# A change to a kernel

A Trainium2 kernel in Tile for eight cores. Each change is traced through the code before it is run; then its result is given, and at the end why.

## The inputs

From the reference program:

~~~python
kernel_name = 'mk_adj_preln_d2_adj_r2_c015ac'
~~~

The reference program's inputs, by name, type and shape, before any split over the cores:

~~~text
x: bfloat16 [64, 128, 512]
adj: bfloat16 [64, 128, 128]
L0_gnn_Wq: bfloat16 [512, 512]
L0_gnn_Wk: bfloat16 [512, 512]
L0_gnn_Wv: bfloat16 [512, 512]
L0_gnn_Wo: bfloat16 [512, 512]
L1_gnn_router_w: bfloat16 [512, 4]
L1_gnn_router_b: bfloat16 [4]
L1_gnn_expert_w: bfloat16 [4, 512, 512]
L1_gnn_bn_gamma: bfloat16 [4, 512]
L1_gnn_bn_beta: bfloat16 [4, 512]
~~~

## The kernel

This version passes the check below.

~~~python
import concourse.bass as bass
import concourse.tile as tile
from concourse import mybir
from concourse.libnrt import PhysicalAddress, get_dma_mask_from_physical
from concourse.masks import make_identity
AF = mybir.ActivationFunctionType
ALU = mybir.AluOpType
BF = mybir.dt.bfloat16
F32 = mybir.dt.float32
U32 = mybir.dt.uint32
NB = 8
D = 512
H = 16
SCALE = D ** (-0.5)
EPS = 1e-5
REC_LO, REC_HI = 1e-25, 1e12
ADJ_MAX = 20.0
def input_shard_spec():
    rows = ("core_a", "core_b", "hbm")
    return {"x": (rows, None, None), "adj": (rows, None, None)}
def _phys_of_rank(arm, rank):
    base = int(arm) - int(arm) % 8
    for pnc in range(8):
        pa = PhysicalAddress.from_phys((base + pnc) % 128, node_id=arm.node_id_4)
        if pa.to_logical() % 8 == rank:
            return pa
    raise AssertionError
def kernel(tc, ins, outs):
    nc = tc.nc
    x_d, adj_d = ins["x"], ins["adj"]
    out = outs[0]
    ew_d = ins["L1_gnn_expert_w"]
    with (
        tc.sbuf_pool(name="const", bufs=1) as cst,
        tc.sbuf_pool(name="work", bufs=2) as wk,
        tc.sbuf_pool(name="small", bufs=4) as sm,
        tc.psum_pool(name="ps", bufs=4) as pp,
        tc.psum_pool(name="pss", bufs=1) as pps,
    ):
        recv = cst.tile([72, D], F32, name="recv")
        land = cst.tile([128, 8, NB, D], BF, name="land")
        with tc.collective(
            replica_groups=[list(range(8))],
            shared_outs=[recv[:], land[:]],
            sems=9,
        ) as cc:
            _body(nc, tc, ins, x_d, adj_d, ew_d, out, cst, wk, sm, pp, pps, recv, land, cc)
def _body(nc, tc, ins, x_d, adj_d, ew_d, out, cst, wk, sm, pp, pps, recv, land, cc):
    ident = cst.tile([128, 128], BF, name="ident")
    make_identity(nc, ident[:])
    two = cst.tile([128, 128], BF, name="two")
    nc.vector.tensor_scalar(two[:], ident[:], 2.0, None, op0=ALU.mult)
    identf = cst.tile([128, 128], F32, name="identf")
    nc.vector.tensor_copy(identf[:], ident[:])
    onesc = cst.tile([128, 1], BF, name="onesc")
    nc.vector.memset(onesc[:], 1.0)
    mhalf = cst.tile([128, 2], F32, name="mhalf")
    nc.vector.memset(mhalf[:], -0.5)
    warm = cst.tile([128, D], BF, name="warm")
    nc.vector.memset(warm[:], 0.0)
    iota = cst.tile([128, 4], F32, name="iota")
    for e in range(4):
        nc.vector.memset(iota[:, e:e + 1], float(e))
    epst = cst.tile([128, 1], F32, name="epst")
    nc.vector.memset(epst[:], EPS)
    xs = cst.tile([128, NB, D], BF, name="xs")
    ads = cst.tile([128, NB, 128], BF, name="ads")
    wall = cst.tile([128, 4, 4, D], BF, name="wall")
    wslot = {"Wq": 0, "Wk": 1, "Wv": 2, "Wo": 3}
    def load_w(eng, k):
        eng.dma_start(out=wall[:, wslot[k]], in_=ins["L0_gnn_" + k].rearrange("(c p) f -> p c f", p=128))
    def load_expert(e):
        nc.sync.dma_start(out=wall[:, e], in_=ew_d[e].rearrange("(c p) k -> p c k", p=128))
    def load_x(b0, b1):
        nc.sync.dma_start(out=xs[:, b0:b1, :], in_=x_d[b0:b1].rearrange("b n d -> n b d"))
    def load_adj(b0, b1):
        nc.sync.dma_start(out=ads[:, b0:b1, :], in_=adj_d[b0:b1].rearrange("b n m -> n b m"))
    load_x(0, 1)
    load_w(nc.scalar, "Wq")
    load_adj(0, 1)
    load_w(nc.scalar, "Wk")
    load_x(1, 2)
    load_w(nc.sync, "Wv")
    load_adj(1, 4)
    load_w(nc.sync, "Wo")
    load_x(2, 4)
    load_adj(4, 8)
    load_x(4, 8)
    rwb = cst.tile([128, 4, 4], BF, name="rwb")
    nc.sync.dma_start(out=rwb[:], in_=ins["L1_gnn_router_w"].rearrange("(c p) e -> p c e", p=128))
    rb = cst.tile([128, 4], BF, name="rb")
    nc.sync.dma_start(out=rb[:], in_=ins["L1_gnn_router_b"][:].partition_broadcast(128))
    gbn = cst.tile([32, 128], BF, name="gbn")
    nc.sync.dma_start(out=gbn[0:16, :], in_=ins["L1_gnn_bn_gamma"].rearrange("e (c k) -> (e c) k", k=128))
    nc.sync.dma_start(out=gbn[16:32, :], in_=ins["L1_gnn_bn_beta"].rearrange("e (c k) -> (e c) k", k=128))
    wt = {}
    def prep_half(k, half):
        if half == 0:
            wt[k] = cst.tile([128, 4, D], BF, name="t" + k)
        ps = pp.tile([128, 2, D], BF, tag="mm", name="mm")
        for j in range(2):
            fc = half * 2 + j
            for dc in range(4):
                nc.tensor.transpose(ps[:, j, dc * 128:(dc + 1) * 128], wall[:, wslot[k], dc, fc * 128:(fc + 1) * 128], ident[:])
        return ps
    def prep_evac(k, half, ps, act=False):
        dst = wt[k][:, 2 * half:2 * half + 2, :]
        if act:
            nc.scalar.copy(dst, ps[:])
        else:
            nc.vector.tensor_copy(dst, ps[:])
    def prep_weight(k, act=()):
        for half in range(2):
            prep_evac(k, half, prep_half(k, half), half in act)
    vaug = cst.tile([128, NB, H, 33], BF, name="vaug")
    recs = cst.tile([128, NB, H], F32, name="recs")
    x1 = cst.tile([128, NB, D], F32, name="x1")
    outT = cst.tile([128, NB, 4, 128], BF, name="outT")
    stat = cst.tile([128, NB, 4, 6], F32, name="stat")
    oneh = cst.tile([128, NB, 4], F32, name="oneh")
    adT = cst.tile([128, NB, 128], BF, name="adT")
    eadT = cst.tile([128, NB, 128], BF, name="eadT")
    sc8 = cst.tile([128, NB + 1, 8], F32, name="sc8")
    idx = [cst.tile([128, 8], U32, name="idx%d" % b) for b in range(NB + 1)]
    tops = {}
    hTs, QTs, KTs, PTs, os_, h2s, pas, pys, ATs, wsels, xns, lnc, rhs_, adTs, rss, prs, phs, vps, pats = ({} for _ in range(19))
    def bank(r):
        return pps.tile([128, 4, 128], F32, tag="S%d" % r, name="S%d" % r)
    def key(b):
        return b if isinstance(b, int) else NB
    def at(t, b):
        if isinstance(b, int):
            return t[:, b]
        v = t[:, bass.ds(b, 1)]
        dims = "abcd"[: len(v.shape) - 2]
        return v.rearrange("p o %s -> p (o a) %s" % (" ".join(dims), " ".join(dims[1:])))
    def ln_stats(src, tag):
        st = sm.tile([128, 6], F32, tag="st" + tag, name="st" + tag)
        nc.vector.bn_stats(st[:], src)
        mv = sm.tile([128, 2], F32, tag="mv" + tag, name="mv" + tag)
        nc.vector.bn_aggr(mv[:], st[:])
        rs = sm.tile([128, 1], F32, tag="rs" + tag, name="rs" + tag)
        ve = sm.tile([128, 1], F32, tag="ve" + tag, name="ve" + tag)
        nc.vector.tensor_scalar(ve[:], mv[:, 1:2], EPS, None, op0=ALU.add)
        nc.gpsimd.tensor_tensor(out=rs[:], in0=ve[:], in1=mhalf[:, 0:1], op=ALU.pow)
        nb = sm.tile([128, 1], F32, tag="nb" + tag, name="nb" + tag)
        nc.gpsimd.tensor_scalar(nb[:], mv[:, 0:1], rs[:, 0:1], -1.0, op0=ALU.mult, op1=ALU.mult)
        return rs, nb
    def f_x(b):
        rs, nb = ln_stats(at(xs, b), "1")
        xn = xns[key(b)] = wk.tile([128, D], BF, tag="xn", name="xn")
        nc.gpsimd.tensor_scalar(xn[:], at(xs, b), rs[:, 0:1], nb[:, 0:1], op0=ALU.mult, op1=ALU.add)
    def f_ph(b):
        return pp.tile([128, 5, 128], BF, tag="mm", name="mm")
    def f_t(b, dve=False):
        first = isinstance(b, int)
        ph = phs.pop(key(b), None) or f_ph(b)
        if first:
            nc.tensor.transpose(ph[:, 4, :], ads[:, b, :], ident[:])
        for fc in range(4):
            nc.tensor.transpose(ph[:, fc, :], xns[key(b)][:, fc * 128:(fc + 1) * 128], ident[:])
        hT = hTs[key(b)] = wk.tile([128, 4, 128], BF, tag="hT", name="hT")
        if dve:
            nc.vector.tensor_scalar(hT[:], ph[:, 0:4, :], 0.0, None, op0=ALU.max)
        else:
            nc.scalar.activation(hT[:], ph[:, 0:4, :], AF.Relu)
        if first:
            phs[b] = ph
            if not dve:
                f_ead(b)
    def f_ead(b):
        nc.scalar.activation(eadT[:, b, :], phs[b][:, 4, :], AF.Exp, scale=2.0)
    def f_ad(b):
        nc.vector.tensor_copy(adT[:, b, :], phs[b][:, 4, :])
    def f_qk(b, qdve=False, which=("Wq", "Wk")):
        for w in which:
            dst = {"Wq": QTs, "Wk": KTs}[w]
            t = dst[key(b)] = wk.tile([128, 4, 128], BF, tag="t" + w, name="t" + w)
            ps = pp.tile([128, 4, 128], F32, tag="mm", name="mm")
            for dc in range(4):
                for fc in range(4):
                    nc.tensor.matmul(ps[:, dc, :], lhsT=wt[w][:, fc, dc * 128:(dc + 1) * 128], rhs=hTs[key(b)][:, fc, :], start=fc == 0, stop=fc == 3)
            if w == "Wq" and qdve:
                nc.vector.tensor_scalar(t[:], ps[:], SCALE, None, op0=ALU.mult)
            elif w == "Wq":
                nc.scalar.activation(t[:], ps[:], AF.Copy, scale=SCALE)
            else:
                nc.scalar.copy(t[:], ps[:])
    def f_v(b, evac=True):
        ps = pp.tile([128, D], F32, tag="mm", name="mm")
        for fc in range(4):
            nc.tensor.matmul(ps[:], lhsT=hTs[key(b)][:, fc, :], rhs=wt["Wv"][:, fc, :], start=fc == 0, stop=fc == 3)
        vps[key(b)] = ps
        if evac:
            f_ve(b)
    def f_ve(b):
        ps = vps[key(b)]
        slot = b if isinstance(b, int) else 0
        nc.scalar.copy(vaug[:, slot, :, 0:32], ps[:].rearrange("p (h d) -> p h d", h=H))
    def f_s(b, mid=None):
        QT, KT = QTs[b], KTs[b]
        S = [bank(r) for r in range(4)]
        PT = PTs[b] = wk.tile([128, 4, 4, 128], BF, tag="PT", name="PT")
        for c in range(4):
            for r in range(4):
                nc.tensor.matmul(S[r][:, c, :], lhsT=KT[32 * r:32 * r + 32, c, :], rhs=QT[32 * r:32 * r + 32, c, :], start=True, stop=True)
        for r in range(4):
            nc.scalar.activation(PT[:, r], S[r][:], AF.Exp)
            if r == 1 and mid is not None:
                mid()
    def f_p(b, cuts=(0, 2, 4), mid=None):
        PT = PTs[b]
        for r0, r1 in zip(cuts, cuts[1:]):
            v = PT[:, r0:r1].rearrange("p r c n -> p (r c) n")
            nc.vector.tensor_tensor(out=v, in0=v, in1=eadT[:, b, :].unsqueeze(1).to_broadcast([128, 4 * (r1 - r0), 128]), op=ALU.mult)
            if mid is not None and r0 == 0:
                mid()
        on(f_at, b - 1)
        for _ in tops.pop(b, ()):
            pass
    def f_pv(b):
        PT = PTs[b]
        o = os_[b] = wk.tile([128, 4, 4, 32], BF, tag="o", name="o")
        pss = []
        for half in range(2):
            ps = bank(half)[:].rearrange("p c n -> p (c n)")[:, 0:264].rearrange("p (i c d) -> p i c d", i=2, c=4)
            for i in range(2):
                for c in range(4):
                    r = 2 * half + i
                    nc.tensor.matmul(ps[:, i, c, :], lhsT=PT[:, r, c, :], rhs=vaug[:, b, 4 * c + r, :], start=True, stop=True)
            rc = recs[:, b, half * 8:half * 8 + 8]
            nc.vector.reciprocal(rc, ps[:, :, :, 32])
            pss.append((half, ps, rc))
        for half, ps, rc in pss:
            nc.vector.tensor_tensor(
                out=o[:].rearrange("p c r d -> p r c d")[:, 2 * half:2 * half + 2], in0=ps[:, :, :, 0:32],
                in1=rc.rearrange("p (i c) -> p i c", i=2).unsqueeze(3).to_broadcast([128, 2, 4, 32]), op=ALU.mult)
    def f_ot(b):
        po = pps.tile([128, 4, 128], BF, tag="S2", name="S2")
        of = os_[key(b)][:].rearrange("p c r d -> p (c r d)")
        for c in range(4):
            nc.tensor.transpose(po[:, c, :], of[:, c * 128:(c + 1) * 128], ident[:])
        oT = os_[key(b)] = wk.tile([128, 4, 128], BF, tag="oT", name="oT")
        nc.scalar.copy(oT[:], po[:])
    def f_wx(b):
        ps = pas[key(b)] = pp.tile([128, D], F32, tag="mm", name="mm")
        nc.tensor.matmul(ps[:], lhsT=ident[:], rhs=at(xs, b), start=True, stop=False)
    def f_ps(b):
        pas[key(b)] = pp.tile([128, D], F32, tag="mm", name="mm")
    def f_wo(b, wx=False):
        ps = pas[key(b)]
        for c in range(4):
            nc.tensor.matmul(ps[:], lhsT=os_[key(b)][:, c, :], rhs=wt["Wo"][:, c, :], start=c == 0 and not wx, stop=c == 3)
    def f_xa(b):
        nc.vector.tensor_tensor(out=at(x1, b), in0=pas[key(b)][:], in1=at(xs, b), op=ALU.add)
        pas[key(b)] = at(x1, b)
    def f_ln(b, b2=None):
        ps = pas[key(b)]
        k = key(b)
        st = sm.tile([128, 6], F32, tag="st2", name="st2")
        src = ps if b2 is not None else ps[:]
        nc.vector.bn_stats(st[:], src)
        top = f_top(b2) if b2 is not None and b2 >= 0 else iter(())
        next(top, None)
        mv = sm.tile([128, 2], F32, tag="mv2", name="mv2")
        nc.vector.bn_aggr(mv[:], st[:])
        next(top, None)
        ve = sm.tile([128, 1], F32, tag="ve2", name="ve2")
        nc.vector.tensor_scalar(ve[:], mv[:, 1:2], EPS, None, op0=ALU.add)
        nm = lnc[k] = sm.tile([128, 1], F32, tag="nm2", name="nm2")
        nc.vector.tensor_scalar(nm[:], mv[:, 0:1], -1.0, None, op0=ALU.mult)
        rs = rss[k] = sm.tile([128, 1], F32, tag="rs2", name="rs2")
        nc.gpsimd.tensor_tensor(out=rs[:], in0=ve[:], in1=mhalf[:, 0:1], op=ALU.pow)
        tops[b2 + 2 if b2 is not None else -1] = top
        rh = rhs_[k] = sm.tile([128, 1], BF, tag="rh2", name="rh2")
        nc.gpsimd.tensor_copy(rh[:], rs[:])
    def f_at(b):
        aT = adTs[key(b)] = wk.tile([128, 128], BF, tag="aT", name="aT")
        nc.vector.tensor_scalar(aT[:], at(adT, b), rss[key(b)][:, 0:1], None, op0=ALU.mult)
    def f_x1(b):
        nc.vector.tensor_copy(at(x1, b), pas[key(b)][:])
    def f_h2(b, sb=True):
        h2 = h2s[key(b)] = wk.tile([128, D], BF, tag="h2", name="h2")
        nc.scalar.activation(h2[:], at(x1, b) if sb else pas[key(b)][:], AF.Relu, bias=lnc[key(b)][:, 0:1])
    def f_pr(b):
        h2 = h2s[key(b)]
        pr = prs[key(b)] = pps.tile([128, 8], F32, tag="S3", name="S3")
        for fc in range(4):
            nc.tensor.matmul(pr[:, fc:fc + 1], lhsT=h2[:, fc * 128:(fc + 1) * 128], rhs=rhs_[key(b)][:], start=True, stop=True)
        mean = lnc[key(b)] = sm.tile([128, 2, 4], BF, tag="mean", name="mean")
        nc.vector.tensor_scalar(mean[:, 0], pr[:, 0:4], 1.0 / 128, None, op0=ALU.mult)
        nc.vector.scalar_tensor_tensor(mean[:, 1], pr[:, 0:4], 1.0 / 128, mean[:, 0], op0=ALU.mult, op1=ALU.subtract)
    def f_pat(b):
        pats[key(b)] = pp.tile([128, 4, 128], F32, tag="mm", name="mm")
    def f_pa(b):
        h2 = h2s[key(b)]
        if key(b) not in pats or not first(b):
            f_pat(b)
        pa = pats[key(b)]
        for fc in range(4):
            nc.tensor.matmul(pa[:, fc, :], lhsT=h2[:, fc * 128:(fc + 1) * 128], rhs=adTs[key(b)][:], start=True, stop=True)
        AT = ATs[key(b)] = wk.tile([128, 4, 128], BF, tag="AT", name="AT")
        nc.scalar.copy(AT[:], pa[:])
    def f_a2(b):
        k = key(b)
        mean = lnc[k]
        pq = prs[k]
        for j in range(2):
            for fc in range(4):
                nc.tensor.matmul(pq[:, 4:8], lhsT=mean[:, j, fc:fc + 1].to_broadcast([128, 128]), rhs=rwb[:, fc, :],
                                 start=j + fc == 0, stop=j + fc == 4)
    def f_sc(b):
        nc.vector.tensor_tensor(out=sc8[:, key(b), 0:4], in0=prs[key(b)][:, 4:8], in1=rb[:], op=ALU.add)
    def f_top(b):
        k = key(b)
        mx = sm.tile([128, 8], F32, tag="mx", name="mx")
        nc.vector.max(mx[:], sc8[:, k, :])
        yield
        nc.vector.max_index(idx[k][:], mx[:], sc8[:, k, :])
        yield
        idf = sm.tile([128, 1], F32, tag="idf", name="idf")
        nc.vector.tensor_copy(idf[:], idx[k][:, 0:1])
        yield
        nc.vector.tensor_scalar(at(oneh, b), iota[:], idf[:, 0:1], None, op0=ALU.is_equal)
    def f_topk(b):
        f_sc(b)
        for _ in f_top(b):
            pass
    def f_ld(b):
        wsels[key(b)] = nc.tensor.value_load(idx[key(b)][0:1, 0:1], min_val=0, max_val=3)
    def first(b):
        return isinstance(b, int)
    def expert_w(b, kc, fc):
        return wall[:, :, fc, kc * 128:(kc + 1) * 128][:, bass.ds(wsels[key(b)], 1), :].rearrange("p o k -> p (o k)")
    def f_py(b):
        pys[key(b)] = pp.tile([128, 4, 128], F32, tag="mm", name="mm")
    def f_y(b, kcs=(0, 1, 2, 3)):
        k = key(b)
        if kcs[0] == 0:
            if k not in pys or not first(b):
                f_py(b)
            if k not in wsels:
                f_ld(b)
        py = pys[k]
        for kc in kcs:
            for fc in range(4):
                nc.tensor.matmul(py[:, kc, :], lhsT=expert_w(b, kc, fc), rhs=ATs[k][:, fc, :], start=fc == 0, stop=fc == 3)
    def f_out(b):
        nc.scalar.copy(at(outT, b), pys[key(b)][:])
    def f_ys(b):
        st = at(stat, b)
        for kc in range(4):
            nc.vector.bn_stats(st[:, kc, :], pys[key(b)][:, kc, :])
    def f_acc(b, eng):
        sv = at(stat, b)
        S2 = sm.tile([128, 4, 2], F32, tag="S2", name="S2")
        sq = sm.tile([128, 4, 2], F32, tag="sq", name="sq")
        u = sm.tile([128, 4], F32, tag="su", name="su")
        pr = sm.tile([128, 4, 4, 2], F32, tag="spr", name="spr")
        pair = sv.rearrange("p c (h s) -> p c h s", h=2)[:, :, :, 1]
        eng.tensor_tensor(out=sq[:], in0=pair, in1=pair, op=ALU.mult)
        eng.tensor_tensor(out=u[:], in0=sv[:, :, 2], in1=sv[:, :, 5], op=ALU.add)
        eng.tensor_tensor(out=S2[:, :, 0], in0=sv[:, :, 1], in1=sv[:, :, 4], op=ALU.add)
        eng.tensor_tensor(out=sq[:, :, 0], in0=sq[:, :, 0], in1=sq[:, :, 1], op=ALU.add)
        if eng is nc.vector:
            eng.scalar_tensor_tensor(S2[:, :, 1], u[:], 1.0 / 64, sq[:, :, 0], op0=ALU.mult, op1=ALU.add)
        else:
            eng.tensor_scalar(u[:], u[:], 1.0 / 64, None, op0=ALU.mult)
            eng.tensor_tensor(out=S2[:, :, 1], in0=u[:], in1=sq[:, :, 0], op=ALU.add)
        eng.tensor_tensor(out=pr[:], in0=S2[:].unsqueeze(2).to_broadcast([128, 4, 4, 2]),
                          in1=at(oneh, b).unsqueeze(1).unsqueeze(3).to_broadcast([128, 4, 4, 2]), op=ALU.mult)
        pv = pay[:, :, 0:8]
        eng.tensor_tensor(out=pv, in0=pv, in1=pr[:].rearrange("p c e j -> p c (e j)"), op=ALU.add)
    def f_cnt():
        nc.vector.tensor_reduce(pay[:, :, 8], oneh[:].rearrange("p b e -> p e b"), axis=mybir.AxisListType.X, op=ALU.add)
    def on(f, b, *a):
        if 0 <= b < NB:
            f(b, *a)
    E = mybir.EngineType
    pay = cst.tile([128, 4, 9], F32, name="pay")
    gb = cst.tile([128, 2, 4, 4], F32, name="gb")
    sel = cst.tile([72, 9], F32, name="sel")
    okv = cst.tile([128, NB, H], F32, name="okv")
    okr = cst.tile([128, 2], BF, name="okr")
    okf = cst.tile([128, 4], F32, name="okf")
    okc = cst.tile([1, 2], U32, name="okc")
    X = mybir.AxisListType.X
    def check_bias(j):
        nc.vector.tensor_reduce(okf[:, 1 + j:2 + j], ads[:, 4 * j:4 * j + 4].rearrange("p b n -> p (b n)"), axis=X, op=ALU.max, apply_absolute_value=True)
    def check_sums():
        nc.vector.tensor_scalar(okv[:], recs[:], REC_LO, None, op0=ALU.is_ge)
        nc.vector.tensor_tensor(out=okf[:, 3:4], in0=okf[:, 1:2], in1=okf[:, 2:3], op=ALU.max)
        nc.vector.scalar_tensor_tensor(okv[:], recs[:], REC_HI, okv[:], op0=ALU.is_le, op1=ALU.mult)
        nc.vector.scalar_tensor_tensor(okv[:], recs[:], 1.0 / 128, okv[:], op0=ALU.not_equal, op1=ALU.mult)
        nc.vector.tensor_reduce(okf[:, 0:1], okv[:].rearrange("p b h -> p (b h)"), axis=X, op=ALU.min)
        nc.vector.scalar_tensor_tensor(okr[:, 0:1], okf[:, 3:4], ADJ_MAX, okf[:, 0:1], op0=ALU.is_le, op1=ALU.mult)
    rep = cst.tile([9, 8, 9], F32, name="rep")
    def prep_tail():
        pg = pp.tile([128, 32], BF, tag="mm", name="mm")
        nc.tensor.transpose(pg[:], gbn[:], ident[0:32, 0:32])
        nc.vector.tensor_copy(gb[:], pg[:].rearrange("p (a e c) -> p a c e", a=2, e=4))
        psel = pp.tile([72, 9], F32, tag="mm", name="mm")
        nc.tensor.transpose(psel[:], rep[:].rearrange("q r p -> q (r p)"), identf[0:9, 0:9])
        nc.vector.tensor_copy(sel[:], psel[:])
    def fill(n, t=None):
        if t is None:
            t = bank(1)[:].rearrange("p c n -> p (c n)")
        for _ in range(n):
            nc.tensor.matmul(t[:], lhsT=warm[:, 0:128], rhs=warm[:], start=True, stop=True)
    with tc.manual_schedule(engines={E.PE, E.Activation, E.DVE, E.Pool, E.SP}):
        fill(8)
        f_x(0)
        nc.gpsimd.memset(vaug[:, :, :, 32:33], 1.0)
        nc.gpsimd.memset(sc8[:], -3.0e38)
        nc.gpsimd.memset(pay[:], 0.0)
        prep_weight("Wq", act=(1,))
        f_t(0)
        prep_weight("Wk")
        f_ad(0)
        f_x(1)
        f_qk(0, True)
        prep_weight("Wv")
        f_s(0, mid=lambda: f_t(1, dve=True) or f_ead(1))
        po = [prep_half("Wo", h) for h in range(2)]
        f_v(0)
        f_x(2)
        f_p(0, mid=lambda: f_ad(1))
        prep_evac("Wo", 0, po[0])
        prep_evac("Wo", 1, po[1], act=True)
        f_qk(1, which=("Wq",))
        f_pv(0)
        f_qk(1, which=("Wk",))
        f_x(3)
        f_ot(0)
        for e in range(4):
            load_expert(e)
        nc.vector.tensor_copy(rep[:], identf[0:9, 0:9].unsqueeze(1).to_broadcast([9, 8, 9]))
        f_t(2)
        f_ad(2)
        prep_tail()
        f_ps(0)
        f_wo(0)
        f_xa(0)
        f_ln(0, -1)
        check_bias(0)
        f_s(1)
        f_h2(0)
        f_p(1)
        f_v(1)
        f_qk(2)
        f_pat(0)
        f_ps(1)
        f_pv(1)
        f_pr(0)
        f_pa(0)
        f_x(4)
        f_v(2)
        f_ot(1)
        f_t(3)
        f_a2(0)
        f_wo(1)
        f_ad(3)
        f_sc(0)
        f_xa(1)
        f_ln(1, 0)
        check_bias(1)
        for i in range(2, NB - 1):
            f_s(i)
            f_h2(i - 1)
            f_p(i)
            f_v(i + 1, False)
            f_qk(i + 1)
            f_ld(i - 2)
            f_ve(i + 1)
            f_pat(i - 1)
            f_ps(i)
            f_py(i - 2)
            if i + 2 < NB:
                phs[i + 2] = f_ph(i + 2)
            f_pv(i)
            f_pr(i - 1)
            f_pa(i - 1)
            on(f_x, i + 3)
            f_y(i - 2, (0, 1, 2))
            f_ot(i)
            on(f_t, i + 2)
            f_y(i - 2, (3,))
            f_ys(i - 2)
            on(f_ad, i + 2)
            f_out(i - 2)
            f_a2(i - 1)
            f_wo(i)
            last = i == NB - 2
            if last:
                f_topk(i - 1)
            else:
                f_sc(i - 1)
            f_xa(i)
            f_ln(i, -1 if last else i - 1)
            f_acc(i - 2, nc.gpsimd)
        b = NB - 1
        f_s(b)
        f_y(b - 2)
        f_h2(b - 1)
        f_out(b - 2)
        f_p(b, cuts=(0, 2, 3, 4))
        pw = pp.tile([128, D], F32, tag="mm", name="mm")
        fill(2, pw)
        f_pv(b)
        f_pr(b - 1)
        f_pa(b - 1)
        f_ys(b - 2)
        fill(3, pw)
        f_wx(b)
        f_ot(b)
        f_a2(b - 1)
        f_topk(b - 1)
        f_wo(b, True)
        f_ln(b)
        f_acc(b - 2, nc.gpsimd)
        check_sums()
        f_y(b - 1)
        f_h2(b, False)
        f_at(b)
        f_pr(b)
        f_pa(b)
        f_out(b - 1)
        fill(1)
        f_a2(b)
        f_topk(b)
        pok = pp.tile([1, 2], F32, tag="mm", name="mm")
        nc.tensor.matmul(pok[:, 0:1], lhsT=okr[:, 0:1], rhs=onesc[:], start=True, stop=True)
        nc.vector.tensor_copy(okc[:, 0:1], pok[:, 0:1])
        f_ys(b - 1)
        f_cnt()
        f_x1(b)
        f_acc(b - 1, nc.gpsimd)
        fill(4)
        f_ld(b)
        for c in range(4):
            py = bank(c)[:, 0, :]
            for fc in range(4):
                nc.tensor.matmul(py, lhsT=expert_w(b, c, fc), rhs=ATs[b][:, fc, :], start=fc == 0, stop=fc == 3)
            nc.vector.bn_stats(stat[:, b, c, :], py)
            nc.scalar.copy(outT[:, b, c, :], py)
        f_acc(b, nc.vector)
    nok = nc.values_load(okc[0:1, 0:1], min_val=0, max_val=128)
    y = cst.tile([128, NB, D], BF, name="y")
    def safe_batch(b):
        k = NB
        f_x(b)
        f_t(b)
        f_v(b)
        o = os_[k] = wk.tile([128, 4, 4, 32], BF, tag="o", name="o")
        va = vaug[:, 0].rearrange("p (c r) d -> p c r d", r=4)
        with tc.For_i(0, 4, 1) as c:
            qk = []
            for w in ("Wq", "Wk"):
                t = wk.tile([128, 128], BF, tag="f" + w, name="f" + w)
                ps = pp.tile([128, 128], F32, tag="mm", name="mm")
                for fc in range(4):
                    nc.tensor.matmul(ps[:], lhsT=wt[w][:, fc, bass.ds(c * 128, 128)], rhs=hTs[k][:, fc, :], start=fc == 0, stop=fc == 3)
                nc.vector.tensor_scalar(t[:], ps[:], SCALE if w == "Wq" else 1.0, None, op0=ALU.mult)
                qk.append(t)
            mx = sm.tile([128, 2, 4], F32, tag="fmx", name="fmx")
            dif = wk.tile([128, 4, 128], F32, tag="fdif", name="fdif")
            Ss = [bank(r) for r in range(4)]
            for r in range(4):
                nc.tensor.matmul(Ss[r][:, 0, :], lhsT=two[:], rhs=at(ads, b), start=True, stop=True)
            for r in range(4):
                p = 32 * r
                nc.tensor.matmul(Ss[r][:, 0, :], lhsT=qk[0][p:p + 32, :], rhs=qk[1][p:p + 32, :], start=False, stop=True, skip_group_check=True)
            for r in range(4):
                Sv = Ss[r][:, 0, :]
                nc.vector.tensor_reduce(mx[:, 0, r:r + 1], Sv, axis=X, op=ALU.max)
                nc.vector.tensor_reduce(mx[:, 1, r:r + 1], Sv, axis=X, op=ALU.min)
                nc.vector.tensor_scalar(dif[:, r], Sv, mx[:, 0, r:r + 1], None, op0=ALU.subtract)
            nz = sm.tile([128, 2, 4], F32, tag="fnz", name="fnz")
            nc.vector.tensor_scalar(nz[:], mx[:], 0.0, None, op0=ALU.not_equal)
            nc.vector.tensor_tensor(out=nz[:, 0], in0=nz[:, 0], in1=nz[:, 1], op=ALU.max)
            PN = wk.tile([128, 4, 128], BF, tag="fPN", name="fPN")
            nc.scalar.activation(PN[:], dif[:], AF.Exp)
            PT = wk.tile([128, 4, 128], BF, tag="fPT", name="fPT")
            pt = pp.tile([128, 4, 128], BF, tag="mm", name="mm")
            for r in range(4):
                nc.tensor.transpose(pt[:, r, :], PN[:, r, :], ident[:])
            nc.vector.tensor_copy(PT[:], pt[:])
            ps = pp.tile([128, 4, 33], F32, tag="mm", name="mm")
            for r in range(4):
                nc.tensor.matmul(ps[:, r, :], lhsT=PT[:, r, :], rhs=va[:, bass.ds(c, 1), r, :].rearrange("p o d -> p (o d)"), start=True, stop=True)
            rc = sm.tile([128, 4], F32, tag="frc", name="frc")
            nc.vector.reciprocal(rc[:], ps[:, :, 32])
            nc.vector.tensor_tensor(out=rc[:], in0=rc[:], in1=nz[:, 0], op=ALU.mult)
            nc.vector.tensor_tensor(out=o[:, bass.ds(c, 1)].rearrange("p o r d -> p (o r) d"), in0=ps[:, :, 0:32],
                                    in1=rc[:].unsqueeze(2).to_broadcast([128, 4, 32]), op=ALU.mult)
        f_ot(b)
        f_ps(b)
        f_wo(b)
        f_xa(b)
        f_ln(b, -1)
        f_at(b)
        f_h2(b)
        f_pr(b)
        f_pa(b)
        f_a2(b)
        f_topk(b)
        f_y(b)
        f_out(b)
        f_ys(b)
        f_acc(b, nc.vector)
    with tc.If(nok < 128, preferred_fallthrough_block=False):
        nc.vector.memset(pay[:], 0.0)
        with tc.For_i(0, NB, 1) as b:
            safe_batch(b)
        f_cnt()
    pt = pp.tile([9, 2, 128], F32, tag="mm", name="mm")
    pt2 = pp.tile([9, 2, 128], F32, tag="mm", name="mm")
    for c in range(4):
        p = (pt, pt2)[c // 2][:, c % 2, :]
        nc.tensor.transpose(p, pay[:, c, :], identf[:])
    mine = cst.tile([9, D], F32, name="mine")
    ptv = pt[:].rearrange("q c k -> q (c k)")
    nc.vector.tensor_copy(mine[:, 0:256], ptv[:, 0:256])
    nc.scalar.copy(mine[:, 256:512], pt2[:].rearrange("q c k -> q (c k)"))
    inc = cc.remote_dma_broadcast_einops(recv[:], mine[:], remote_sem=cc.sems[0], repeat="R p f -> S (R p) f")
    cc.wait_inc(cc.sems[0], inc, acquire=[recv[:]])
    ptot = pp.tile([128, 4, 9], F32, tag="mm", name="mm")
    for c in range(4):
        nc.tensor.matmul(ptot[:, c, :], lhsT=recv[:, c * 128:(c + 1) * 128], rhs=sel[:], start=True, stop=True)
    rc = cst.tile([128, 4], F32, name="rc")
    nc.vector.tensor_scalar(rc[:], ptot[:, :, 8], 2.0, 1.0 / 64, op0=ALU.mult, op1=ALU.max)
    nc.vector.reciprocal(rc[:], rc[:])
    mv = cst.tile([128, 4, 4, 2], F32, name="bnmv")
    nc.vector.tensor_tensor(out=mv[:], in0=ptot[:, :, 0:8].rearrange("p c (e j) -> p c e j", j=2),
                            in1=rc[:].unsqueeze(1).unsqueeze(3).to_broadcast([128, 4, 4, 2]), op=ALU.mult)
    mean = mv[:, :, :, 0]
    sq = cst.tile([128, 4, 4], F32, name="bnsq")
    nc.vector.tensor_tensor(out=sq[:], in0=mean, in1=mean, op=ALU.mult)
    var = cst.tile([128, 4, 4], F32, name="bnv")
    nc.vector.tensor_tensor(out=var[:], in0=mv[:, :, :, 1], in1=sq[:], op=ALU.subtract)
    sd = cst.tile([128, 4, 4], F32, name="bnsd")
    nc.scalar.activation(sd[:], var[:], AF.Sqrt, bias=epst[:, 0:1])
    inv = cst.tile([128, 4, 4], F32, name="bninv")
    nc.vector.reciprocal(inv[:], sd[:])
    ss = cst.tile([128, 2, 4, 4], F32, name="ss")
    nc.vector.tensor_tensor(out=ss[:, 0], in0=inv[:], in1=gb[:, 0], op=ALU.mult)
    nc.vector.tensor_tensor(out=sq[:], in0=mean, in1=ss[:, 0], op=ALU.mult)
    nc.vector.tensor_tensor(out=ss[:, 1], in0=gb[:, 1], in1=sq[:], op=ALU.subtract)
    sbs = []
    def select(b0, n, eng):
        pr2 = cst.tile([128, n, 8, 4], F32, name="pr2_%d" % b0)
        eng.tensor_tensor(
            out=pr2[:], in0=ss[:].rearrange("p a c e -> p (a c) e").unsqueeze(1).to_broadcast([128, n, 8, 4]),
            in1=oneh[:, b0:b0 + n].unsqueeze(2).to_broadcast([128, n, 8, 4]), op=ALU.mult)
        sb = cst.tile([128, n, 8], F32, name="sb_%d" % b0)
        nc.vector.tensor_reduce(sb[:].rearrange("p b a -> p (b a)"), pr2[:].rearrange("p b a e -> p (b a) e"), axis=X, op=ALU.add)
        sbs.extend(sb[:, j] for j in range(n))
    select(0, 1, nc.vector)
    for b in range(NB):
        z = cst.tile([128, 4, 128], BF, name="z%d" % b)
        engs = "vvag" if b == 0 else ("vvaa" if b % 2 else "vaaa")
        for c in range(4):
            args = dict(out=z[:, c, :], in0=outT[:, b, c, :], scalar1=sbs[b][:, c:c + 1], scalar2=sbs[b][:, 4 + c:5 + c], op0=ALU.mult, op1=ALU.add)
            if engs[c] == "v":
                nc.vector.tensor_scalar(**args)
            elif engs[c] == "g":
                nc.gpsimd.tensor_scalar(**args)
            else:
                nc.scalar.activation(z[:, c, :], outT[:, b, c, :], AF.Identity, scale=sbs[b][:, c:c + 1], bias=sbs[b][:, 4 + c:5 + c])
        if b == 0:
            select(1, NB - 1, nc.gpsimd)
        pz = pp.tile([128, 4, 128], BF, tag="mm", name="mm")
        for c in range(4):
            nc.tensor.transpose(pz[:, c, :], z[:, c, :], ident[:])
        nc.vector.scalar_tensor_tensor(y[:, b, :], pz[:].rearrange("p c n -> p (c n)"), 0.0, x1[:, b, :], op0=ALU.max, op1=ALU.add)
    P = mybir.EngineType.Pool
    SP = mybir.EngineType.SP
    ov = out.rearrange("(r b) n k -> n r b k", r=8)
    for arm in tc.SwitchCoreId([P, SP], n=128):
        rank = arm.logical % 8
        if rank == 0:
            cc.wait_entry_barrier(synchronizes=[land[:]])
            masks = [get_dma_mask_from_physical(_phys_of_rank(arm, r).phys, arm.pa.phys) for r in range(1, 8)]
            inc = sum(m.bit_count() for m in masks)
            def own(b):
                if b < NB:
                    nc.sync.dma_start(out=ov[:, 0, b, :], in_=y[:, b, :])
            own(0)
            own(1)
            for b in range(NB):
                own(b + 2)
                cc.wait_inc(cc.sems[1 + b], inc, acquire=[land[:, 1:8, b, :]])
                nc.sync.dma_start(out=ov[:, 1:8, b, :], in_=land[:, 1:8, b, :])
        else:
            dst = _phys_of_rank(arm, 0)
            mask = get_dma_mask_from_physical(arm.pa.phys, dst.phys)
            for b in range(NB):
                cc.remote_dma(land[:, rank, b, :], y[:, b, :], remote_sem=cc.sems[1 + b], pid=dst.pnc, routing_id=dst.rid, dma_engine_mask=mask)
~~~

## The check

Each version is built for the chip and then run in the instruction-level simulator with its race detector on. The run must end, and the outputs must be finite and agree with the reference within bounds. A version can fail by a data race, a semaphore race, a deadlock, NaN or inf, wrong values, a read of memory that it has not written, or a refusal by the build. The simulator fills memory that was never written with NaN and refuses most reads of bytes that still belong to an earlier tile. Tile gives a tile its slot at its first write; tiles of one tag take their slots in the order in which the code first writes them, while other ready work may be reordered; a deadlock over slots is found when the kernel is built.

## Change 1, to the kernel above

~~~diff
--- before.py
+++ after.py
@@ -37,7 +37,7 @@
         tc.psum_pool(name="ps", bufs=4) as pp,
         tc.psum_pool(name="pss", bufs=1) as pps,
     ):
-        recv = cst.tile([72, D], F32, name="recv")
+        recv = cst.tile([96, D], F32, name="recv")
         land = cst.tile([128, 8, NB, D], BF, name="land")
         with tc.collective(
             replica_groups=[list(range(8))],
@@ -236,7 +236,7 @@
                 out=o[:].rearrange("p c r d -> p r c d")[:, 2 * half:2 * half + 2], in0=ps[:, :, :, 0:32],
                 in1=rc.rearrange("p (i c) -> p i c", i=2).unsqueeze(3).to_broadcast([128, 2, 4, 32]), op=ALU.mult)
     def f_ot(b):
-        po = pps.tile([128, 4, 128], BF, tag="S2", name="S2")
+        po = pps.tile([128, 4, 128], BF, tag="S2", name="S2") if first(b) else pp.tile([128, 4, 128], BF, tag="mm", name="mm")
         of = os_[key(b)][:].rearrange("p c r d -> p (c r d)")
         for c in range(4):
             nc.tensor.transpose(po[:, c, :], of[:, c * 128:(c + 1) * 128], ident[:])
@@ -277,14 +277,12 @@
     def f_at(b):
         aT = adTs[key(b)] = wk.tile([128, 128], BF, tag="aT", name="aT")
         nc.vector.tensor_scalar(aT[:], at(adT, b), rss[key(b)][:, 0:1], None, op0=ALU.mult)
-    def f_x1(b):
-        nc.vector.tensor_copy(at(x1, b), pas[key(b)][:])
     def f_h2(b, sb=True):
         h2 = h2s[key(b)] = wk.tile([128, D], BF, tag="h2", name="h2")
         nc.scalar.activation(h2[:], at(x1, b) if sb else pas[key(b)][:], AF.Relu, bias=lnc[key(b)][:, 0:1])
     def f_pr(b):
         h2 = h2s[key(b)]
-        pr = prs[key(b)] = pps.tile([128, 8], F32, tag="S3", name="S3")
+        pr = prs[key(b)] = pps.tile([128, 8], F32, tag="S3", name="S3") if first(b) else pp.tile([128, 8], F32, tag="mm", name="mm")
         for fc in range(4):
             nc.tensor.matmul(pr[:, fc:fc + 1], lhsT=h2[:, fc * 128:(fc + 1) * 128], rhs=rhs_[key(b)][:], start=True, stop=True)
         mean = lnc[key(b)] = sm.tile([128, 2, 4], BF, tag="mean", name="mean")
@@ -372,14 +370,14 @@
         pv = pay[:, :, 0:8]
         eng.tensor_tensor(out=pv, in0=pv, in1=pr[:].rearrange("p c e j -> p c (e j)"), op=ALU.add)
     def f_cnt():
-        nc.vector.tensor_reduce(pay[:, :, 8], oneh[:].rearrange("p b e -> p e b"), axis=mybir.AxisListType.X, op=ALU.add)
+        nc.vector.tensor_reduce(pay[:, 0, 8:12], oneh[:].rearrange("p b e -> p e b"), axis=mybir.AxisListType.X, op=ALU.add)
     def on(f, b, *a):
         if 0 <= b < NB:
             f(b, *a)
     E = mybir.EngineType
-    pay = cst.tile([128, 4, 9], F32, name="pay")
+    pay = cst.tile([128, 4, 12], F32, name="pay")
     gb = cst.tile([128, 2, 4, 4], F32, name="gb")
-    sel = cst.tile([72, 9], F32, name="sel")
+    ind = cst.tile([96, 12], F32, name="ind")
     okv = cst.tile([128, NB, H], F32, name="okv")
     okr = cst.tile([128, 2], BF, name="okr")
     okf = cst.tile([128, 4], F32, name="okf")
@@ -391,17 +389,20 @@
         nc.vector.tensor_scalar(okv[:], recs[:], REC_LO, None, op0=ALU.is_ge)
         nc.vector.tensor_tensor(out=okf[:, 3:4], in0=okf[:, 1:2], in1=okf[:, 2:3], op=ALU.max)
         nc.vector.scalar_tensor_tensor(okv[:], recs[:], REC_HI, okv[:], op0=ALU.is_le, op1=ALU.mult)
+        yield
         nc.vector.scalar_tensor_tensor(okv[:], recs[:], 1.0 / 128, okv[:], op0=ALU.not_equal, op1=ALU.mult)
+        yield
         nc.vector.tensor_reduce(okf[:, 0:1], okv[:].rearrange("p b h -> p (b h)"), axis=X, op=ALU.min)
         nc.vector.scalar_tensor_tensor(okr[:, 0:1], okf[:, 3:4], ADJ_MAX, okf[:, 0:1], op0=ALU.is_le, op1=ALU.mult)
-    rep = cst.tile([9, 8, 9], F32, name="rep")
+    rep = cst.tile([12, 8, 12], F32, name="rep")
     def prep_tail():
         pg = pp.tile([128, 32], BF, tag="mm", name="mm")
         nc.tensor.transpose(pg[:], gbn[:], ident[0:32, 0:32])
         nc.vector.tensor_copy(gb[:], pg[:].rearrange("p (a e c) -> p a c e", a=2, e=4))
-        psel = pp.tile([72, 9], F32, tag="mm", name="mm")
-        nc.tensor.transpose(psel[:], rep[:].rearrange("q r p -> q (r p)"), identf[0:9, 0:9])
-        nc.vector.tensor_copy(sel[:], psel[:])
+        psel = pp.tile([96, 12], F32, tag="mm", name="mm")
+        nc.tensor.transpose(psel[:], rep[:].rearrange("q r p -> q (r p)"), identf[0:12, 0:12])
+        nc.vector.tensor_copy(ind[:, 0:8], psel[:, 0:8])
+        nc.vector.tensor_scalar(ind[:, 8:12], psel[:, 8:12], 2.0, None, op0=ALU.mult)
     def fill(n, t=None):
         if t is None:
             t = bank(1)[:].rearrange("p c n -> p (c n)")
@@ -434,7 +435,7 @@
         f_ot(0)
         for e in range(4):
             load_expert(e)
-        nc.vector.tensor_copy(rep[:], identf[0:9, 0:9].unsqueeze(1).to_broadcast([9, 8, 9]))
+        nc.vector.tensor_copy(rep[:], identf[0:12, 0:12].unsqueeze(1).to_broadcast([12, 8, 12]))
         f_t(2)
         f_ad(2)
         prep_tail()
@@ -518,32 +519,34 @@
         f_wo(b, True)
         f_ln(b)
         f_acc(b - 2, nc.gpsimd)
-        check_sums()
+        checks = check_sums()
+        next(checks)
         f_y(b - 1)
         f_h2(b, False)
         f_at(b)
+        next(checks)
         f_pr(b)
+        for _ in checks:
+            pass
         f_pa(b)
         f_out(b - 1)
-        fill(1)
+        nc.scalar.copy(x1[:, b, :], pas[b][:])
+        pok = pp.tile([1, 2], F32, tag="mm", name="mm")
+        nc.tensor.matmul(pok[:, 0:1], lhsT=okr[:, 0:1], rhs=onesc[:], start=True, stop=True)
         f_a2(b)
         f_topk(b)
-        pok = pp.tile([1, 2], F32, tag="mm", name="mm")
-        nc.tensor.matmul(pok[:, 0:1], lhsT=okr[:, 0:1], rhs=onesc[:], start=True, stop=True)
         nc.vector.tensor_copy(okc[:, 0:1], pok[:, 0:1])
         f_ys(b - 1)
         f_cnt()
-        f_x1(b)
         f_acc(b - 1, nc.gpsimd)
-        fill(4)
+        fill(3)
         f_ld(b)
-        for c in range(4):
-            py = bank(c)[:, 0, :]
+        py = pys[b] = [bank(c)[:, 0, :] for c in range(4)]
+        for c in range(4):
             for fc in range(4):
-                nc.tensor.matmul(py, lhsT=expert_w(b, c, fc), rhs=ATs[b][:, fc, :], start=fc == 0, stop=fc == 3)
-            nc.vector.bn_stats(stat[:, b, c, :], py)
-            nc.scalar.copy(outT[:, b, c, :], py)
-        f_acc(b, nc.vector)
+                nc.tensor.matmul(py[c], lhsT=expert_w(b, c, fc), rhs=ATs[b][:, fc, :], start=fc == 0, stop=fc == 3)
+        pf = pp.tile([128, D], F32, tag="mm", name="mm")
+        fill(4, pf)
     nok = nc.values_load(okc[0:1, 0:1], min_val=0, max_val=128)
     y = cst.tile([128, NB, D], BF, name="y")
     def safe_batch(b):
@@ -564,7 +567,7 @@
                 qk.append(t)
             mx = sm.tile([128, 2, 4], F32, tag="fmx", name="fmx")
             dif = wk.tile([128, 4, 128], F32, tag="fdif", name="fdif")
-            Ss = [bank(r) for r in range(4)]
+            Ss = [pp.tile([128, 4, 128], F32, tag="mm", name="mm") for r in range(4)]
             for r in range(4):
                 nc.tensor.matmul(Ss[r][:, 0, :], lhsT=two[:], rhs=at(ads, b), start=True, stop=True)
             for r in range(4):
@@ -607,68 +610,80 @@
         f_y(b)
         f_out(b)
         f_ys(b)
-        f_acc(b, nc.vector)
+        for c in range(4):
+            nc.vector.tensor_copy(pys[NB - 1][c], pys[k][:, c, :])
     with tc.If(nok < 128, preferred_fallthrough_block=False):
         nc.vector.memset(pay[:], 0.0)
         with tc.For_i(0, NB, 1) as b:
             safe_batch(b)
+        with tc.For_i(0, NB - 1, 1) as b:
+            f_acc(b, nc.vector)
         f_cnt()
-    pt = pp.tile([9, 2, 128], F32, tag="mm", name="mm")
-    pt2 = pp.tile([9, 2, 128], F32, tag="mm", name="mm")
-    for c in range(4):
-        p = (pt, pt2)[c // 2][:, c % 2, :]
-        nc.tensor.transpose(p, pay[:, c, :], identf[:])
-    mine = cst.tile([9, D], F32, name="mine")
-    ptv = pt[:].rearrange("q c k -> q (c k)")
-    nc.vector.tensor_copy(mine[:, 0:256], ptv[:, 0:256])
-    nc.scalar.copy(mine[:, 256:512], pt2[:].rearrange("q c k -> q (c k)"))
+    b = NB - 1
+    sel = cst.tile([96, NB, 3], F32, name="sel")
+    psel = cst.tile([96, NB, 3, 4], F32, name="psel")
+    gbb = cst.tile([128, 2, 4, NB], F32, name="gbb")
+    pgb = cst.tile([128, 8, NB, 4], F32, name="pgb")
+    mine = cst.tile([12, D], F32, name="mine")
+    rc = cst.tile([128, NB], F32, name="rc")
+    mv = cst.tile([128, 4, NB, 2], F32, name="bnmv")
+    sq = cst.tile([128, 4, NB], F32, name="bnsq")
+    var = cst.tile([128, 4, NB], F32, name="bnv")
+    sd = cst.tile([128, 4, NB], F32, name="bnsd")
+    inv = cst.tile([128, 4, NB], F32, name="bninv")
+    ss = cst.tile([128, 2, 4, NB], F32, name="ss")
+    with tc.manual_schedule(engines={E.PE, E.Activation, E.DVE, E.Pool, E.SP}):
+        for c in range(4):
+            nc.vector.bn_stats(stat[:, b, c, :], pys[b][c])
+        for c in range(4):
+            nc.scalar.copy(outT[:, b, c, :], pys[b][c])
+        f_acc(b, nc.vector)
+        pt = pp.tile([12, 2, 128], F32, tag="mm", name="mm")
+        pt2 = pp.tile([12, 2, 128], F32, tag="mm", name="mm")
+        for c in range(4):
+            nc.tensor.transpose((pt, pt2)[c // 2][:, c % 2, :], pay[:, c, :], identf[:])
+        nc.vector.tensor_copy(mine[:, 0:256], pt[:].rearrange("q c k -> q (c k)"))
+        nc.scalar.copy(mine[:, 256:512], pt2[:].rearrange("q c k -> q (c k)"))
+        pf = pp.tile([128, D], F32, tag="mm", name="mm")
+        fill(6, pf)
+        nc.vector.tensor_tensor(
+            out=psel[:, :, 0:2, :], in0=ind[:, 0:8].rearrange("p (e j) -> p j e", j=2).unsqueeze(1).to_broadcast([96, NB, 2, 4]),
+            in1=oneh[0:96].unsqueeze(2).to_broadcast([96, NB, 2, 4]), op=ALU.mult)
+        nc.vector.tensor_tensor(out=psel[:, :, 2, :], in0=ind[:, 8:12].unsqueeze(1).to_broadcast([96, NB, 4]), in1=oneh[0:96], op=ALU.mult)
+        nc.vector.tensor_reduce(sel[:].rearrange("p b j -> p (b j)"), psel[:].rearrange("p b j e -> p (b j) e"), axis=X, op=ALU.add)
+        nc.vector.tensor_tensor(
+            out=pgb[:], in0=gb[:].rearrange("p a c e -> p (a c) e").unsqueeze(2).to_broadcast([128, 8, NB, 4]),
+            in1=oneh[:].unsqueeze(1).to_broadcast([128, 8, NB, 4]), op=ALU.mult)
+        nc.vector.tensor_reduce(gbb[:].rearrange("p a c b -> p (a c b)"), pgb[:].rearrange("p a b e -> p (a b) e"), axis=X, op=ALU.add)
     inc = cc.remote_dma_broadcast_einops(recv[:], mine[:], remote_sem=cc.sems[0], repeat="R p f -> S (R p) f")
     cc.wait_inc(cc.sems[0], inc, acquire=[recv[:]])
-    ptot = pp.tile([128, 4, 9], F32, tag="mm", name="mm")
+    pts = [pp.tile([128, n, NB, 3], F32, tag="mm", name="mm") for n in (1, 3)]
     for c in range(4):
-        nc.tensor.matmul(ptot[:, c, :], lhsT=recv[:, c * 128:(c + 1) * 128], rhs=sel[:], start=True, stop=True)
-    rc = cst.tile([128, 4], F32, name="rc")
-    nc.vector.tensor_scalar(rc[:], ptot[:, :, 8], 2.0, 1.0 / 64, op0=ALU.mult, op1=ALU.max)
-    nc.vector.reciprocal(rc[:], rc[:])
-    mv = cst.tile([128, 4, 4, 2], F32, name="bnmv")
-    nc.vector.tensor_tensor(out=mv[:], in0=ptot[:, :, 0:8].rearrange("p c (e j) -> p c e j", j=2),
-                            in1=rc[:].unsqueeze(1).unsqueeze(3).to_broadcast([128, 4, 4, 2]), op=ALU.mult)
+        nc.tensor.matmul(pts[c > 0][:, c - (c > 0)].rearrange("p b j -> p (b j)"), lhsT=recv[:, c * 128:(c + 1) * 128],
+                         rhs=sel[:].rearrange("p b j -> p (b j)"), start=True, stop=True)
+    nc.vector.reciprocal(rc[:], pts[0][:, 0, :, 2])
+    for (c0, c1), pt in zip(((0, 1), (1, 4)), pts):
+        nc.vector.tensor_tensor(out=mv[:, c0:c1], in0=pt[:, :, :, 0:2],
+                                in1=rc[:].unsqueeze(1).unsqueeze(3).to_broadcast([128, c1 - c0, NB, 2]), op=ALU.mult)
     mean = mv[:, :, :, 0]
-    sq = cst.tile([128, 4, 4], F32, name="bnsq")
     nc.vector.tensor_tensor(out=sq[:], in0=mean, in1=mean, op=ALU.mult)
-    var = cst.tile([128, 4, 4], F32, name="bnv")
     nc.vector.tensor_tensor(out=var[:], in0=mv[:, :, :, 1], in1=sq[:], op=ALU.subtract)
-    sd = cst.tile([128, 4, 4], F32, name="bnsd")
     nc.scalar.activation(sd[:], var[:], AF.Sqrt, bias=epst[:, 0:1])
-    inv = cst.tile([128, 4, 4], F32, name="bninv")
     nc.vector.reciprocal(inv[:], sd[:])
-    ss = cst.tile([128, 2, 4, 4], F32, name="ss")
-    nc.vector.tensor_tensor(out=ss[:, 0], in0=inv[:], in1=gb[:, 0], op=ALU.mult)
+    nc.vector.tensor_tensor(out=ss[:, 0], in0=inv[:], in1=gbb[:, 0], op=ALU.mult)
     nc.vector.tensor_tensor(out=sq[:], in0=mean, in1=ss[:, 0], op=ALU.mult)
-    nc.vector.tensor_tensor(out=ss[:, 1], in0=gb[:, 1], in1=sq[:], op=ALU.subtract)
-    sbs = []
-    def select(b0, n, eng):
-        pr2 = cst.tile([128, n, 8, 4], F32, name="pr2_%d" % b0)
-        eng.tensor_tensor(
-            out=pr2[:], in0=ss[:].rearrange("p a c e -> p (a c) e").unsqueeze(1).to_broadcast([128, n, 8, 4]),
-            in1=oneh[:, b0:b0 + n].unsqueeze(2).to_broadcast([128, n, 8, 4]), op=ALU.mult)
-        sb = cst.tile([128, n, 8], F32, name="sb_%d" % b0)
-        nc.vector.tensor_reduce(sb[:].rearrange("p b a -> p (b a)"), pr2[:].rearrange("p b a e -> p (b a) e"), axis=X, op=ALU.add)
-        sbs.extend(sb[:, j] for j in range(n))
-    select(0, 1, nc.vector)
+    nc.vector.tensor_tensor(out=ss[:, 1], in0=gbb[:, 1], in1=sq[:], op=ALU.subtract)
     for b in range(NB):
         z = cst.tile([128, 4, 128], BF, name="z%d" % b)
         engs = "vvag" if b == 0 else ("vvaa" if b % 2 else "vaaa")
         for c in range(4):
-            args = dict(out=z[:, c, :], in0=outT[:, b, c, :], scalar1=sbs[b][:, c:c + 1], scalar2=sbs[b][:, 4 + c:5 + c], op0=ALU.mult, op1=ALU.add)
+            args = dict(out=z[:, c, :], in0=outT[:, b, c, :], scalar1=ss[:, 0, c, b:b + 1], scalar2=ss[:, 1, c, b:b + 1], op0=ALU.mult, op1=ALU.add)
             if engs[c] == "v":
                 nc.vector.tensor_scalar(**args)
             elif engs[c] == "g":
                 nc.gpsimd.tensor_scalar(**args)
             else:
-                nc.scalar.activation(z[:, c, :], outT[:, b, c, :], AF.Identity, scale=sbs[b][:, c:c + 1], bias=sbs[b][:, 4 + c:5 + c])
-        if b == 0:
-            select(1, NB - 1, nc.gpsimd)
+                nc.scalar.activation(z[:, c, :], outT[:, b, c, :], AF.Identity, scale=ss[:, 0, c, b:b + 1], bias=ss[:, 1, c, b:b + 1])
         pz = pp.tile([128, 4, 128], BF, tag="mm", name="mm")
         for c in range(4):
             nc.tensor.transpose(pz[:, c, :], z[:, c, :], ident[:])
@@ -687,8 +702,9 @@
                     nc.sync.dma_start(out=ov[:, 0, b, :], in_=y[:, b, :])
             own(0)
             own(1)
+            own(2)
             for b in range(NB):
-                own(b + 2)
+                own(b + 3)
                 cc.wait_inc(cc.sems[1 + b], inc, acquire=[land[:, 1:8, b, :]])
                 nc.sync.dma_start(out=ov[:, 1:8, b, :], in_=land[:, 1:8, b, :])
         else:
~~~

### Trace

1. Hunks in order.
- `recv` goes from 72 to 96 rows.
- `f_ot` and `f_pr`: the dynamic-index case moves from tags S2 and S3 to `mm`.
- `f_x1` is dropped.
- `f_cnt` writes `pay[:, 0, 8:12]`; `pay` becomes [128,4,12]; the old `sel` gives way to `ind` [96,12].
- `check_sums` becomes a generator; `rep` is [12,8,12].
- Tail of the first schedule: `x1` is copied on ScalarE, `pok` comes earlier, the last expert result stays in `pys[7]` (banks S0 to S3), and `pf` is added.
- `safe_batch`: `Ss` moves to `mm`, results are copied into `pys[7]`, and `f_acc` gets its own loop.
- A second manual schedule holds the statistics of batch 7, `mine`, `sel` and `gbb`.
- The normalisation works per batch; `own(2)` now stands before the loop.

2. Row layout. `rep[q,r,p]` is `identf[q,p]`, so `psel` [96,12] is 1 where row%12 equals the column. `ind[:,8:12]` is doubled. Rows arrive as `"R p f -> S (R p) f"`: 8×12 = 96, matching `recv`. Inside a core, rows 0 to 7 follow `p c (e j)` from `f_acc`, and `ind[:, 0:8]` is unpacked as `(e j)`. The layouts agree.

3. Counts. `f_cnt` reduces [128,4,8] into four columns of c=0 only. Are columns 8:12 of c=1..3 ever written? `nc.gpsimd.memset(pay[:], 0.0)` covers all of them, and the slow path clears them again. Only `pts[0][:, 0, :, 2]`, the c=0 product, is read as a count. It equals 2·count of the expert chosen by batch b. Batch b itself is counted, so it is at least 2 and the removed `max` against 1/64 is not missed. The old rc was 1/(2·cnt) too, so the values agree.

4. Shapes of the new vector operands. `psel[:, :, 0:2, :]` is [96,8,2,4]; `in0` has free strides 0,1,2 and `in1` 4,0,1: three free dimensions, as in the former `select`. Both inputs start at partition 0. `pgb` is [128,8,8,4] with (a c), b, e; the reduction gives 64 values, and `gbb` is 2·4·8 = 64. `sel` holds 8·3 = 24 values. The matmul has K=96, lhsT [96,128], rhs [96,24], output 24 columns. `pts[1]` takes 72 fp32, within one 2 KiB bank. Everything is fp32.

5. The `mm` ring (four slots) in the tail. In order: T1 py(5), T2 pw, T3 pat(6), T4 `f_wx(7)`, T5 py(6), T6 pat(7), T7 `pok`, T8 `pf`. T5 needs T1: `f_out(5)` and `f_ys(5)` both stand before `f_y(6)`. T7 needs T3, read by the AT(6) copy long before. T8 needs T4, whose last reader is `nc.scalar.copy(x1[:, b, :], pas[b][:])`; ScalarE reaches it after `f_out(6)`, which needs only `f_y(6)`, earlier on TensorE. The chain has no cycle.

6. Does the earlier `pok` matmul block? It needs `okr`. VectorE order: `f_at(7)`, not_equal, the two mean operations (need `f_pr` matmuls), reduce, `okr`. TensorE order: `f_pr`, `f_pa`, `pok`, `f_a2`. VectorE asks nothing of `f_a2` before `okr`; its `f_sc` comes later. All pieces of the generator run: two `next` calls reach the second yield, and the `for` drains the reduce and `okr` before `pok`.

7. S banks. `fill(3)` writes a new S1 tile; its predecessor `f_pv(7)` has been read by the reciprocal and multiply. `pys[7]` then takes S0 to S3; S3's earlier tile `pr(7)` ends at `f_sc(7)`, S2's at the `oT` copy. These four tiles now live across the `If`. Would anything inside ask for an S tag, with `bufs=1`? `f_ot` and `f_pr` test `first(b)`, false for the loop variable, and `Ss` is `pp.tile`. `fill` is not called there. That question ends at those two conditional expressions.

8. `mm` in the slow path. Per `c` trip: two projection tiles, four `Ss`, `pt`, `ps`. The projections are released by `tensor_scalar` before the third and fourth `Ss` need slots; `f_v`'s tile is evacuated by `f_ve`, and `ph` by Relu. All four `Ss` fill the ring; `pt` waits for `Ss[0]`, read by VectorE into `dif`, which needs no further slot. After the loop come po, ps, pr, pat, py: the fifth takes po's slot, freed by the `oT` copy. `pr` stays alive to `f_sc` with at most three others. It does not wedge.

9. Slow-path values. Each trip b=0..7 copies `pys[k][:, c, :]` into `pys[NB - 1][c]`: one PSUM input, fp32 PSUM output, legal for VectorE. After trip 7 the banks hold batch 7. The `f_acc` loop covers 0..6, with `stat` and `oneh` written by `f_ys` and `f_top`; batch 7 is added once, after the `If`. In the fast path `f_acc(6)` precedes it, so each batch is counted once on either path.

10. Second schedule. `bn_stats` and ScalarE copies read the same banks. Concurrent reads of one bank by these engines collide per the Trainium skill's PSUM page, but each pair touches one tile, so the dependency tracking puts the copy behind the `bn_stats`. `pt` follows `f_acc(7)` through `pay`. `pt`, `pt2` and the new `pf` reuse finished slots; `pok`'s tile was read into `okc`. Both halves of `mine` are written before the broadcast.

11. Batch 7's `x1` now comes from ScalarE, from the same `pas[7]` as before, which includes the residual through `f_wx`. `f_x1` has no callers left.

12. Normalisation. `pts[0]` is read by VectorE while TensorE fills `pts[1]`: different tiles, so different banks. `mv` is written for 0:1 and 1:4, covering all four chunks before `mean`. `ss[:, 0, c, b:b + 1]` is [128,1].

13. Output. `own(0..2)` then `own(b+3)` give 0..7 once each under `if b < NB`. They read only local `y`, and no remote sender is held. Semaphores 1 to 8 and their waits are unchanged.

14. Weighing. No fault was found. The riskiest access is the long-lived `pys[7]` in S0 to S3 across the conditional, closed by `if first(b) else pp.tile(...)` and the `Ss` line. The doubling in `ind` and the c=0 count agree with the old arithmetic. A second manual schedule after the conditional leaves some doubt, but nothing printed refuses it. The forecast is a pass.

Verdict before the run: it passes the check (chance of passing: 84 in 100).

### Result

The version passed the check.

## Why change 1 passed

A near version deadlocked:

~~~text
concourse.bass_interp.DeadlockException: Deadlock detected!
Tile mm_2093 (needed by I-2067, BassTileConditionalBlock from kernel.py::616) is waiting for a slot of tag 'mm' (without tag= or offset=, a tile's tag is its name) of pool 'ps' (bufs=4); only 1 of that tag's slots is held (by mm_1874), but this control-flow block can't start until as many are free as its body uses.
If the tiles on a line above must be live at the same time, raise bufs= for their tag or give some of them another tag.
Core 0, ins I-2312, InstBNStats from kernel.py::638 deadlocked waiting for instruction I-2268, InstBNStats from kernel.py::353 to complete in instruction I-2312
[cut]
~~~

From that version to this one:

~~~diff
--- before.py
+++ after.py
@@ -278,6 +278,4 @@
         aT = adTs[key(b)] = wk.tile([128, 128], BF, tag="aT", name="aT")
         nc.vector.tensor_scalar(aT[:], at(adT, b), rss[key(b)][:, 0:1], None, op0=ALU.mult)
-    def f_x1(b):
-        nc.vector.tensor_copy(at(x1, b), pas[key(b)][:])
     def f_h2(b, sb=True):
         h2 = h2s[key(b)] = wk.tile([128, D], BF, tag="h2", name="h2")
@@ -533,4 +531,5 @@
         f_pa(b)
         f_out(b - 1)
+        nc.scalar.copy(x1[:, b, :], pas[b][:])
         pok = pp.tile([1, 2], F32, tag="mm", name="mm")
         nc.tensor.matmul(pok[:, 0:1], lhsT=okr[:, 0:1], rhs=onesc[:], start=True, stop=True)
@@ -657,5 +656,4 @@
             in1=oneh[:].unsqueeze(1).to_broadcast([128, 8, NB, 4]), op=ALU.mult)
         nc.vector.tensor_reduce(gbb[:].rearrange("p a c b -> p (a c b)"), pgb[:].rearrange("p a b e -> p (a b) e"), axis=X, op=ALU.add)
-        f_x1(b)
     inc = cc.remote_dma_broadcast_einops(recv[:], mine[:], remote_sem=cc.sems[0], repeat="R p f -> S (R p) f")
     cc.wait_inc(cc.sems[0], inc, acquire=[recv[:]])
~~~

The place most easily broken is the conditional block, whose body needs `mm` slots while tiles made before it may still hold some. The rule comes from the message: the block "can't start until as many are free as its body uses". The body's `mm` tiles, the four of `Ss` among them, use all four slots of `ps` (bufs=4), so no `mm` tile that the body does not use may stay live across the `If`.

`pas[7]`, made by `f_wx(b)`, is an `mm` tile. Here its last reader is `nc.scalar.copy(x1[:, b, :], pas[b][:])`, in the first schedule, so its slot is free before the block. The near version instead read it through `f_x1(b)` at the end of the second schedule, after the block. The message reports one slot held, by mm_1874; that is `pas[7]`, the only `mm` tile made before the block that the near version reads after it. The block waits for that slot, while the slot's last reader stands behind `bn_stats` instructions that wait for the block: I-2312 waits for I-2268, the `f_ys` statistics. Neither side can move.

The other long-lived tiles, `pys[7]`, hold tags S0 to S3. The block takes no S slot, because `f_ot` and `f_pr` test `first(b)` and `Ss` uses `pp`.

On a chip. No chip run of this version is shown, and a pass in the simulator leaves that open.

The trace in hindsight. The forecast was right. Step 5 decided it by naming `nc.scalar.copy(x1[:, b, :], pas[b][:])` as the last reader of `pas[7]`, but it tied this only to `pf`. Its "T8 needs T4" is false, and so are "T5 needs T1" and "T7 needs T3": slots come from a free pool, so a tile needs any free slot of its tag, not that of the tile four before it. At T5 the slot of `pw`, which nothing reads, could be free, and by T8 `py(6)` and `pat(7)` could be finished. The near run agrees, since its block found only one slot held, that of `pas[7]`, although `pf` precedes the block.

Step 8 rightly counted four `Ss` filling the ring but never asked whether an outside `mm` tile was live at the block's entry. Step 7 asked that only of the S tags. The pass settles step 14's doubt about a second manual schedule after the conditional. No step rested on left-out lines.

To carry over. When a read of a pool tile moves past a Tile conditional, add the tiles of that tag still live at its entry that its body does not use to the slots its body uses, and check that the sum fits `bufs`.
